# A change to a kernel

A Trainium2 kernel in Tile for eight cores. Each change is traced through the code before it is run; then its result is given, and at the end why.

## The inputs

From the reference program:

~~~python
kernel_name = 'mk_xattn_ffn_d1_seqx_r4_3c2c3c'
~~~

The reference program's inputs, by name, type and shape, before any split over the cores:

~~~text
x: bfloat16 [16, 256, 256]
ctx_1024: bfloat16 [16, 256, 256]
L0_xattn_ifgate_w: bfloat16 [16, 768]
L0_xattn_ifgate_b: bfloat16 [16]
L0_xattn_outnorm_w: bfloat16 [256]
L0_ffn_w1_w: bfloat16 [1024, 256]
L0_ffn_w1_s: bfloat16 [1024]
L0_ffn_w2_w: bfloat16 [1024, 256]
L0_ffn_w2_s: bfloat16 [1024]
L0_ffn_h1_w: bfloat16 [1024, 1024]
L0_ffn_h1_s: bfloat16 [1024]
L0_ffn_h2_w: bfloat16 [1024, 1024]
L0_ffn_h2_s: bfloat16 [1024]
L0_ffn_w3_w: bfloat16 [256, 1024]
L0_ffn_w3_s: bfloat16 [256]
~~~

## The kernel

This version passes the check below.

~~~python
import ml_dtypes
import numpy as np
import concourse.bass as bass
import concourse.tile as tile
from concourse import mybir
from concourse.replica_groups import get_cc_xor_peer_info
BF = mybir.dt.bfloat16
F32 = mybir.dt.float32
I32 = mybir.dt.int32
AF = mybir.ActivationFunctionType
ALU = mybir.AluOpType
AX = mybir.AxisListType
CORES = ("core_a", "core_b", "hbm")
GROUPS = [list(range(8))]
def input_shard_spec():
    return {
        "x": (CORES, None, None),
        "ctx_1024": (CORES, None, None),
        "L0_ffn_w1_w": (CORES, None),
        "L0_ffn_w2_w": (CORES, None),
        "L0_ffn_h1_w": (CORES, None),
        "L0_ffn_h2_w": (CORES, None),
        "L0_ffn_w3_w": (None, CORES),
        "L0_ffn_w1_s": (CORES,),
        "L0_ffn_w2_s": (CORES,),
    }
def _consts():
    k = np.arange(128)
    diag = (k[:, None] // 32 == (np.arange(132) // 33)[None, :]).astype(np.float32)
    sel = -((k[:, None] % 32 == np.arange(16)[None, :]) & (k[:, None] < 80)).astype(np.float32)
    return np.concatenate([sel, diag], axis=1).astype(ml_dtypes.bfloat16)
def kernel(tc, ins, outs):
    nc = tc.nc
    out = outs[0]
    x, ctx = ins["x"], ins["ctx_1024"]
    V, S, G, T = nc.vector, nc.scalar, nc.gpsimd, nc.tensor
    LN_SC = float(-0.5 * np.log(32.0))
    with (
        tc.tile_pool(name="sb", bufs=1) as sb,
        tc.tile_pool(name="wk", bufs=2) as wk,
        tc.tile_pool(name="psd", bufs=4, space=bass.MemoryType.PSUM) as psd,
        tc.tile_pool(name="psg", bufs=1, space=bass.MemoryType.PSUM) as psg,
        tc.tile_pool(name="psm", bufs=3, space=bass.MemoryType.PSUM) as psm,
    ):
        def mbank(shape, dt=F32):
            return psm.tile(shape, dt, name="mb", tag="mb")
        def dbank(shape, dt=F32):
            return psd.tile(shape, dt, name="db", tag="db")
        ctl = nc.inline_tensor(_consts(), name="ctl")
        x_sb = sb.tile([128, 4, 256], BF, name="x_sb")
        ctx_sb = sb.tile([128, 4, 256], BF, name="ctx_sb")
        cl = sb.tile([128, 148], BF, name="cl")
        gw = sb.tile([16, 768], BF, name="gw")
        gbias = sb.tile([128, 16], BF, name="gbias")
        w12n = sb.tile([128, 2, 256], BF, name="w12n")
        h1n = sb.tile([128, 1024], BF, name="h1n")
        h2n = sb.tile([128, 1024], BF, name="h2n")
        w3n = sb.tile([128, 2, 128], BF, name="w3n")
        scb = sb.tile([128, 4], BF, name="scb")
        hs = sb.tile([16, 128], BF, name="hs")
        onw = sb.tile([128, 256], BF, name="onw")
        S.preload_act_table_set("natural_log_exp_and_others")
        nc.sync.dma_start(out=x_sb[:], in_=x.rearrange("b (j p) d -> p (b j) d", p=128))
        nc.sync.dma_start(out=gw[:], in_=ins["L0_xattn_ifgate_w"][:, :])
        nc.sync.dma_start(out=ctx_sb[:], in_=ctx.rearrange("b (j p) d -> p (b j) d", p=128))
        nc.sync.dma_start(out=cl[:], in_=ctl[:])
        nc.sync.dma_start(out=gbias[:], in_=ins["L0_xattn_ifgate_b"][None, :].to_broadcast([128, 16]))
        nc.sync.dma_start(out=w12n[:, 0, :], in_=ins["L0_ffn_w1_w"][:, :])
        nc.sync.dma_start(out=w12n[:, 1, :], in_=ins["L0_ffn_w2_w"][:, :])
        nc.sync.dma_start(out=h1n[:], in_=ins["L0_ffn_h1_w"][:, :])
        for i, n in enumerate(("w1", "w2")):
            nc.sync.dma_start(out=scb[:, i : i + 1], in_=ins[f"L0_ffn_{n}_s"].rearrange("(p a) -> p a", a=1))
        for i, n in enumerate(("h1", "h2")):
            nc.sync.dma_start(out=hs[8 * i : 8 * i + 8, :], in_=ins[f"L0_ffn_{n}_s"].rearrange("(o p) -> o p", p=128))
        nc.sync.dma_start(out=scb[:, 2:4], in_=ins["L0_ffn_w3_s"].rearrange("(a p) -> p a", p=128))
        nc.sync.dma_start(out=h2n[:], in_=ins["L0_ffn_h2_w"][:, :])
        nc.sync.dma_start(out=w3n[:], in_=ins["L0_ffn_w3_w"].rearrange("(a p) k -> p a k", p=128))
        nc.sync.dma_start(out=onw[:], in_=ins["L0_xattn_outnorm_w"][None, :].to_broadcast([128, 256]))
        diag = cl[:, 16:148]
        sc = sb.tile([128, 4], F32, name="sc")
        hsT = sb.tile([128, 16], F32, name="hsT")
        def affine(name, dt, on, off, step, mult, base, cmp):
            t = sb.tile([128, 128], dt, name=name)
            G.memset(t[:], on)
            G.affine_select(out=t[:], in_=t[:], pattern=[[step, 128]], compare_op=cmp, fill=off, base=base, channel_multiplier=mult)
            return t[:]
        ident = affine("ident", BF, 1.0, 0.0, -1, 1, 0, ALU.is_equal)
        maskn = affine("maskn", BF, 0.0, -30000.0, 1, -1, 0, ALU.is_ge)
        upper = affine("upper", F32, 1.0, 0.0, 1, -1, 0, ALU.is_ge)
        identf = affine("identf", F32, 1.0, 0.0, -1, 1, 0, ALU.is_equal)
        last = affine("last", F32, 1.0, 0.0, 0, 1, -127, ALU.is_equal)
        def const(name, shape, dt, value):
            t = sb.tile(shape, dt, name=name)
            V.memset(t[:], value)
            return t
        onesb = const("onesb", [128, 128], BF, 1.0)
        eps5 = const("eps5", [128, 1], F32, 1e-5)
        zero1 = const("zero1", [128, 1], F32, 0.0)
        eps2 = const("eps2", [128, 1], F32, 2.5e-15)
        mhalf = const("mhalf", [128, 8], F32, -0.5)
        neg15 = const("neg15", [128, 1], F32, -15.0)
        lnsc = const("lnsc", [128, 1], F32, LN_SC)
        onesf = const("onesf", [128, 128], F32, 1.0)
        ninf = const("ninf", [16, 256], F32, -3.0e38)
        a3 = const("a3", [128, 2, 80], BF, 0.0)
        mS = const("mS", [128, 256], BF, 0.0)
        aS = const("aS", [128, 256], BF, 0.0)
        nident = sb.tile([128, 128], BF, name="nident")
        V.tensor_scalar(out=nident[:], in0=ident, scalar1=-1.0, scalar2=None, op0=ALU.mult)
        vaug = sb.tile([128, 4, 8, 33], BF, name="vaug")
        V.memset(vaug[:, :, :, 32:33], 1.0)
        w12mine = sb.tile([128, 4, 128], BF, name="w12mine")
        h1mine = sb.tile([128, 8, 128], BF, name="h1mine")
        h2mine = sb.tile([128, 8 * 128 + 256], BF, name="h2mine")
        w12all = sb.tile([128, 8, 4, 128], BF, name="w12all")
        h1all = sb.tile([128, 8, 8, 128], BF, name="h1all")
        h2all = sb.tile([128, 8, 8 * 128 + 256], BF, name="h2all")
        omine = sb.tile([128, 4, 256], BF, name="omine")
        stage = sb.tile([128, 4, 8, 256], BF, name="stage")
        E = mybir.EngineType
        with (
            tc.collective(
                replica_groups=GROUPS, shared_outs=[w12all[:], h1all[:], h2all[:], stage[:]], sems=7
            ) as cc,
        ):
            sems = cc.sems
            ms = tc.manual_schedule(engines={E.PE, E.Activation, E.DVE, E.Pool})
            ms.__enter__()
            def exchange(k, dst, src, pattern):
                inc = cc.remote_dma_broadcast_einops(dst, src, remote_sem=sems[k], repeat=pattern)
                cc.wait_inc(sems[k], inc, acquire=[dst])
            order = [(0, 0), (0, 1), (1, 0), (1, 1)]
            xT = sb.tile([128, 2, 512], BF, name="xT")
            kT = sb.tile([128, 2, 512], BF, name="kT")
            gwT = sb.tile([128, 6, 16], BF, name="gwT")
            st = sb.tile([128, 4, 6], F32, name="st")
            mv = sb.tile([128, 4, 2], F32, name="mv")
            rs = sb.tile([128, 4], F32, name="rs")
            sel = sb.tile([128, 16, 128], BF, name="sel")
            G.tensor_copy(out=sel[:], in_=cl[:, 0:16].unsqueeze(2).to_broadcast([128, 16, 128]))
            G.tensor_copy(out=sc[:, 0:2], in_=scb[:, 0:2])
            G.tensor_copy(out=vaug[:, :, :, 0:32], in_=ctx_sb[:].rearrange("p t (h e) -> p t h e", h=8))
            dps = {}
            def mask(b, i, warm=False):
                dps[b, i] = dbank([128, 2, 2, 128])[:]
                remask(dps[b, i], warm)
            def remask(dp, warm=True):
                T.matmul(out=dp, lhsT=ident, rhs=maskn.unsqueeze(1).unsqueeze(1).to_broadcast([128, 2, 2, 128]), start=True, stop=warm)
            wbs = [mbank([128, 512])]
            def warm(n):
                for _ in range(n):
                    T.matmul(out=wbs[-1][:], lhsT=onesb[:], rhs=onesb[:].unsqueeze(1).to_broadcast([128, 4, 128]), start=True, stop=True)
            warm(5)
            for g in range(2):
                px = mbank([128, 512], BF)
                for t in range(4):
                    T.transpose(out=px[:, t * 128 : t * 128 + 128], in_=x_sb[:, t, g * 128 : g * 128 + 128], identity=ident)
                S.copy(out=xT[:, g, :], in_=px[:])
            pg = psg.tile([128, 6, 16], BF, name="pg", tag="gb")
            for c in range(6):
                T.transpose(out=pg[:, c, :], in_=gw[:, c * 128 : c * 128 + 128], identity=ident[0:16, 0:16])
            for jb, (j, b) in enumerate(order):
                V.bn_stats(out=st[:, jb, :], in_=x_sb[:, 2 * b + j, :])
            V.tensor_copy(out=gwT[:], in_=pg[:])
            for jb in range(4):
                V.bn_aggr(out=mv[:, jb, :], in_=st[:, jb, :])
            for g in range(2):
                pk = mbank([128, 512], BF) if g == 0 else dbank([128, 512], BF)
                for t in range(4):
                    T.transpose(out=pk[:, t * 128 : t * 128 + 128], in_=ctx_sb[:, t, g * 128 : g * 128 + 128], identity=ident)
                if g:
                    V.tensor_copy(out=kT[:, g, :], in_=pk[:])
                else:
                    S.copy(out=kT[:, g, :], in_=pk[:])
            S.activation(out=rs[:], in_=mv[:, :, 1], func=AF.Ln, bias=eps5[:])
            S.activation(out=rs[:], in_=rs[:], func=AF.Exp, scale=-0.5)
            gx = mbank([128, 5, 16])
            for c in range(2):
                T.matmul(out=gx[:, 4, :], lhsT=onesb[:], rhs=gwT[:, c, :], start=c == 0, stop=c == 1)
            for jb, (j, b) in enumerate(order):
                tok = (b * 2 + j) * 128
                for c in range(2):
                    T.matmul(out=gx[:, jb, :], lhsT=xT[:, c, tok : tok + 128], rhs=gwT[:, c, :], start=c == 0, stop=c == 1)
            gk = mbank([128, 4, 16])
            for jb, (j, b) in enumerate(order):
                tok = (b * 2 + j) * 128
                for n, c in enumerate((2, 4, 3, 5)):
                    T.matmul(out=gk[:, jb, :], lhsT=kT[:, c % 2, tok : tok + 128], rhs=gwT[:, c, :], start=n == 0, stop=n == 3)
            gs = sb.tile([128, 4, 16], F32, name="gs")
            pkb = sb.tile([128, 4, 16], F32, name="pkb")
            q_sb = sb.tile([128, 4, 256], BF, name="q_sb")
            def qnorm(t):
                jb = 2 * (t % 2) + t // 2
                V.tensor_scalar(out=q_sb[:, t, :], in0=x_sb[:, t, :], scalar1=mv[:, jb, 0:1], scalar2=rs[:, jb : jb + 1],
                                op0=ALU.subtract, op1=ALU.mult)
            V.tensor_tensor(out=gs[:], in0=gx[:, 4:5, :].to_broadcast([128, 4, 16]),
                            in1=mv[:, :, 0:1].to_broadcast([128, 4, 16]), op=ALU.mult)
            qnorm(0)
            V.tensor_tensor(out=gs[:], in0=gx[:, 0:4, :], in1=gs[:], op=ALU.subtract)
            V.tensor_tensor(out=pkb[:], in0=gk[:], in1=gbias[:].unsqueeze(1).to_broadcast([128, 4, 16]), op=ALU.add)
            V.tensor_tensor(out=gs[:], in0=gs[:], in1=rs[:].unsqueeze(2).to_broadcast([128, 4, 16]), op=ALU.mult)
            V.tensor_tensor(out=gs[:], in0=gs[:], in1=pkb[:], op=ALU.add)
            qnorm(1)
            gr = sb.tile([128, 4, 16], F32, name="gr")
            fu = sb.tile([128, 4, 8], F32, name="fu")
            S.activation(out=gs[:], in_=gs[:], func=AF.Exp, scale=2.0 / 15.0)
            S.activation(out=gs[:], in_=gs[:], func=AF.Ln, bias=1.0)
            S.activation(out=gr[:], in_=gs[:], func=AF.Exp, scale=-1.0)
            S.activation(out=fu[:], in_=gr[:, :, 8:16], func=AF.Exp, scale=30.0, bias=neg15[:])
            S.activation(out=fu[:], in_=fu[:], func=AF.Ln, bias=1.0)
            def apart(b, i, stop=False):
                for j in range(2):
                    T.matmul(out=dps[b, i][:, :, j, :], lhsT=aS[:, j * 128 : j * 128 + 128],
                             rhs=sel[:, 8 * b + i : 8 * b + i + 5 : 4, :], start=False, stop=stop and j == 1)
            def mpart(b, i, stop=False):
                for g in range(2):
                    T.matmul(out=dps[b, i][:, g, :, :], lhsT=sel[:, 8 * b + 4 * g + i, :], rhs=mS[:], start=False, stop=stop and g == 1)
            Ss = sb.tile([128, 4, 512], BF, name="Ss")
            s1 = {}
            def scores(b, i):
                sp = dbank([128, 2, 2, 128]) if b else mbank([128, 2, 2, 128])
                sl = slice(32 * i, 32 * i + 32)
                for g in range(2):
                    for j in range(2):
                        tok = (2 * b + j) * 128
                        T.matmul(out=sp[:, g, j, :], lhsT=kT[sl, g, tok : tok + 128], rhs=qT[sl, g, tok : tok + 128],
                                 start=True, stop=True)
                s1[b, i] = sp[:].rearrange("p g j t -> p (g j t)")
            def qtrans(b):
                pq = dbank([128, 2, 256], BF) if b else mbank([128, 2, 256], BF)
                for j in range(2):
                    for g in range(2):
                        T.transpose(out=pq[:, g, j * 128 : j * 128 + 128], in_=q_sb[:, 2 * b + j, g * 128 : g * 128 + 128], identity=ident)
                return pq
            qT = sb.tile([128, 2, 512], BF, name="qT")
            mask(0, 0)
            mask(0, 1)
            mask(0, 2, True)
            pq = qtrans(0)
            V.tensor_copy(out=qT[:, :, 0:256], in_=pq[:])
            pwh = dbank([128, 8, 128], BF)
            for k in range(8):
                T.transpose(out=pwh[:, k, :], in_=h1n[:, k * 128 : k * 128 + 128], identity=ident)
            scores(0, 0)
            S.copy(out=Ss[:, 0, :], in_=s1[0, 0])
            scores(0, 1)
            S.copy(out=Ss[:, 1, :], in_=s1[0, 1])
            scores(0, 2)
            S.copy(out=Ss[:, 2, :], in_=s1[0, 2])
            qnorm(2)
            qnorm(3)
            for m in range(2):
                V.tensor_scalar(out=w12n[:, m, :], in0=w12n[:, m, :], scalar1=sc[:, m : 1 + m], scalar2=None, op0=ALU.mult)
            gb = psg.tile([128, 512], F32, name="gb", tag="gb")
            lp, a0, mp, aT = gb[:, 0:32], gb[:, 64:80], gb[:, 96:128], gb[0:16, 128:384]
            fuf = fu[:].rearrange("p a h -> p (a h)")
            T.matmul(out=lp, lhsT=upper, rhs=fuf, start=True, stop=False)
            T.matmul(out=lp[:, 16:32], lhsT=onesf[:], rhs=fuf[:, 0:16], start=False, stop=True)
            scores(0, 3)
            S.copy(out=Ss[:, 3, :], in_=s1[0, 3])
            aa = sb.tile([128, 32], F32, name="aa")
            aaj = aa[:].rearrange("p (j h) -> p j h", j=2)
            ar = sb.tile([128, 2, 16], F32, name="ar")
            V.scalar_tensor_tensor(out=a3[:, :, 0:16].rearrange("p j (b h) -> p j b h", b=2),
                                   in0=gr[:, :, 0:8].rearrange("p (j b) h -> p j b h", b=2), scalar=-30.0,
                                   in1=lp.rearrange("p (j b h) -> p j b h", j=2, b=2), op0=ALU.mult, op1=ALU.add)
            V.scalar_tensor_tensor(out=aa[:].rearrange("p (a h) -> p a h", h=8), in0=gr[:, :, 0:8], scalar=-30.0,
                                   in1=lp.rearrange("p (a h) -> p a h", h=8), op0=ALU.mult, op1=ALU.add)
            V.tensor_tensor(out=ar[:], in0=aaj, in1=a3[:, :, 0:16], op=ALU.subtract)
            V.tensor_copy(out=a3[:, :, 32:48], in_=ar[:])
            V.tensor_tensor(out=a3[:, :, 64:80], in0=ar[:], in1=a3[:, :, 32:48], op=ALU.subtract)
            for j in range(2):
                T.transpose(out=aT[:, j * 128 : j * 128 + 128], in_=aa[:, 16 * j : 16 * j + 16], identity=identf)
            V.tensor_tensor_scan(out=mS[0:16, :], data0=aT, data1=ninf[:], initial=-3.0e38, op0=ALU.max, op1=ALU.max)
            pw = mbank([128, 4, 128], BF)
            for m in range(2):
                for k in range(2):
                    T.transpose(out=pw[:, 2 * m + k, :], in_=w12n[:, m, k * 128 : k * 128 + 128], identity=ident)
            pa = mbank([80, 2, 128])
            for j in range(2):
                T.matmul(out=pa[:, j, :], lhsT=a3[:, j, :], rhs=nident[:], start=True, stop=True)
            remask(dps[0, 2], False)
            S.copy(out=aS[0:80, :], in_=pa[:].rearrange("p j t -> p (j t)"))
            S.copy(out=w12mine[:], in_=pw[:])
            exchange(0, w12all[:], w12mine[:], "R p k f -> S p R k f")
            V.tensor_copy(out=h1mine[:], in_=pwh[:])
            exchange(1, h1all[:], h1mine[:], "R p k f -> S p R k f")
            G.tensor_copy(out=sc[:, 2:4], in_=scb[:, 2:4])
            for a in range(2):
                G.tensor_scalar(out=w3n[:, a, :], in0=w3n[:, a, :], scalar1=sc[:, 2 + a : 3 + a], scalar2=None, op0=ALU.mult)
            Ds, Ps = {}, {}
            def decay(b, i):
                dd = wk.tile([128, 512], BF, name="dd", tag=f"dd{i}")
                S.activation(out=dd[:], in_=dps[b, i].rearrange("p g j t -> p (g j t)"), func=AF.Exp, bias=lnsc[:])
                Ds[b, i] = dd
            def weigh(b, i):
                src = s1[b, i] if b else Ss[:, i, :]
                pp = wk.tile([128, 2, 2, 128], BF, name="pp", tag=f"pp{i}")
                V.tensor_tensor(out=pp[:].rearrange("p g j t -> p (g j t)"), in0=src, in1=Ds[b, i][:], op=ALU.mult)
                Ps[b, i] = pp
            mpart(0, 0)
            apart(0, 0, True)
            decay(0, 0)
            mpart(0, 1)
            apart(0, 1, True)
            decay(0, 1)
            T.matmul(out=a0, lhsT=mS[0:16, 127:128].to_broadcast([16, 128]), rhs=ident[0:16, 0:16], start=True, stop=True)
            for j in range(2):
                T.matmul(out=mp[:, 16 * j : 16 * j + 16], lhsT=mS[0:16, j * 128 : j * 128 + 128], rhs=ident[0:16, 0:16], start=True, stop=True)
            mT = sb.tile([128, 32], F32, name="mT")
            V.tensor_copy(out=mT[:], in_=mp)
            ee = sb.tile([128, 64], F32, name="ee")
            V.tensor_tensor(out=ee[:, 0:16], in0=aa[:, 0:16], in1=a0, op=ALU.subtract)
            V.scalar_tensor_tensor(out=ee[:, 16:32], in0=a0, scalar=LN_SC, in1=mT[:, 16:32], op0=ALU.add, op1=ALU.subtract)
            V.scalar_tensor_tensor(out=ee[:, 32:64], in0=lp, scalar=-15.0, in1=mT[:], op0=ALU.add, op1=ALU.subtract)
            S.activation(out=ee[:], in_=ee[:], func=AF.Exp)
            mpart(0, 2)
            apart(0, 2, True)
            decay(0, 2)
            mask(0, 3)
            mpart(0, 3)
            apart(0, 3, True)
            decay(0, 3)
            weigh(0, 0)
            weigh(0, 1)
            weigh(0, 2)
            gain = sb.tile([128, 256], BF, name="gain")
            qs = sb.tile([128, 2, 256], BF, name="qs")
            qsT = sb.tile([128, 2, 2, 128], BF, name="qsT")
            vws = []
            def stateweights(b):
                vw = wk.tile([128, 8, 33], BF, name="vw", tag="vw")
                G.tensor_tensor(out=vw[:], in0=vaug[:, 2 * b, :, :],
                                in1=ee[:, 8 * b : 8 * b + 8].unsqueeze(2).to_broadcast([128, 8, 33]), op=ALU.mult)
                vws.append(vw)
                G.tensor_tensor(out=qs[:, b, :].rearrange("p (h e) -> p h e", h=8), in0=q_sb[:, 2 * b + 1, :].rearrange("p (h e) -> p h e", h=8),
                                in1=ee[:, 16 + 8 * b : 24 + 8 * b].unsqueeze(2).to_broadcast([128, 8, 32]), op=ALU.mult)
            def qstrans(b):
                pq = (dbank if b else mbank)([128, 2, 128], BF)
                for g in range(2):
                    T.transpose(out=pq[:, g, :], in_=qs[:, b, g * 128 : g * 128 + 128], identity=ident)
                S.copy(out=qsT[:, b], in_=pq[:])
            stateweights(0)
            def h2_transposes():
                pw = psg.tile([128, 8, 128], BF, name="ph2", tag="gb")
                for k in range(8):
                    T.transpose(out=pw[:, k, :], in_=h2n[:, k * 128 : k * 128 + 128], identity=ident)
                return pw
            x1 = sb.tile([128, 4, 256], F32, name="x1")
            x1h = sb.tile([128, 4, 256], BF, name="x1h")
            xn = sb.tile([128, 4, 256], BF, name="xn")
            xnT = sb.tile([128, 2, 512], BF, name="xnT")
            num = sb.tile([128, 4, 8, 33], BF, name="num")
            hh = sb.tile([128, 4, 256], BF, name="hh")
            ng = sb.tile([128, 4, 256], BF, name="ng")
            mss, cbds, opb, sqs, dns, fs, s2s, m2s, rss = {}, {}, {}, {}, {}, {}, {}, {}, {}
            def state(b, bank):
                cp = bank([128, 2, 132])
                for g in range(2):
                    T.matmul(out=cp[:, g, :], lhsT=ctx_sb[:, 2 * b, g * 128 : g * 128 + 128],
                             rhs=vws[b][:, 4 * g : 4 * g + 4, :].rearrange("p h e -> p (h e)"), start=True, stop=True)
                cbd = wk.tile([128, 2, 132], BF, name="cbd", tag="cbd")
                V.tensor_tensor(out=cbd[:], in0=cp[:], in1=diag.unsqueeze(1).to_broadcast([128, 2, 132]), op=ALU.mult)
                cbds[b] = cbd
            def pv(t, bank):
                b, j = divmod(t, 2)
                op = bank([128, 8, 33])
                if j:
                    for g in range(2):
                        T.matmul(out=op[:, 4 * g : 4 * g + 4, :], lhsT=qsT[:, b, g, :], rhs=cbds[b][:, g, :], start=g == 0, stop=False)
                for h in range(8):
                    g, i = h // 4, h % 4
                    T.matmul(out=op[:, h, :], lhsT=Ps[b, i][:, g, j, :], rhs=vaug[:, t, h, :], start=j == 0, stop=j == 0 or h == 7)
                opb[t] = op
            def numer(t):
                sq = wk.tile([128, 8, 32], F32, name="sq", tag="sq")
                S.activation(out=sq[:], in_=opb[t][:, :, 0:32], func=AF.Square, scale=float(32.0**-0.5))
                S.copy(out=num[:, t], in_=opb[t][:])
                sqs[t] = sq
            def gained(t):
                G.tensor_tensor(out=ng[:, t, :].rearrange("p (h e) -> p h e", h=8), in0=num[:, t, :, 0:32],
                                in1=gain[:].rearrange("p (h e) -> p h e", h=8), op=ALU.mult)
            def denom(t):
                b, j = divmod(t, 2)
                em = ee[:, 32 + 16 * j + 8 * b : 40 + 16 * j + 8 * b]
                dn = wk.tile([128, 8], F32, name="dn", tag="dn")
                V.scalar_tensor_tensor(out=dn[:], in0=opb[t][:, :, 32], scalar=-1.0, in1=em, op0=ALU.mult, op1=ALU.max)
                dns[t] = dn
            def denom2(t):
                dn = dns[t]
                V.tensor_tensor(out=dn[:], in0=dn[:], in1=opb[t][:, :, 32], op=ALU.max)
            def denom3(t):
                dn = dns[t]
                V.scalar_tensor_tensor(out=dn[:], in0=dn[:], scalar=1e-4, in1=dn[:], op0=ALU.add, op1=ALU.mult)
            def meansq(t):
                ms = wk.tile([128, 8], F32, name="ms", tag="ms")
                V.tensor_reduce(out=ms[:], in_=sqs[t][:], axis=AX.X, op=ALU.add)
                mss[t] = ms
            def fsum(t):
                ms = mss[t]
                f = wk.tile([128, 8], F32, name="f", tag="f")
                V.scalar_tensor_tensor(out=f[:], in0=dns[t][:], scalar=1e-6, in1=ms[:], op0=ALU.mult, op1=ALU.add)
                fs[t] = f
            def headnorm(t):
                f = fs[t]
                if t < 2:
                    S.activation(out=f[:], in_=f[:], func=AF.Ln, bias=eps2[:])
                    S.activation(out=f[:], in_=f[:], func=AF.Exp, scale=-0.5)
                else:
                    G.tensor_scalar(out=f[:], in0=f[:], scalar1=2.5e-15, scalar2=None, op0=ALU.add)
                    G.tensor_tensor(out=f[:], in0=f[:], in1=mhalf[:], op=ALU.pow)
            def heads(t):
                V.tensor_tensor(out=hh[:, t, :].rearrange("p (h e) -> p h e", h=8), in0=ng[:, t, :].rearrange("p (h e) -> p h e", h=8),
                                in1=fs[t][:].unsqueeze(2).to_broadcast([128, 8, 32]), op=ALU.mult)
            def addx(t):
                V.tensor_tensor(out=x1h[:, t, :], in0=hh[:, t, :], in1=x_sb[:, t, :], op=ALU.add)
            def stats(t):
                s2 = wk.tile([128, 6], F32, name="s2", tag="s2")
                V.bn_stats(out=s2[:], in_=x1h[:, t, :])
                s2s[t] = s2
            def aggr(t):
                m2 = wk.tile([128, 2], F32, name="m2", tag="m2")
                V.bn_aggr(out=m2[:], in_=s2s[t][:])
                r = wk.tile([128, 1], F32, name="r", tag="r")
                if t < 1:
                    S.activation(out=r[:], in_=m2[:, 1:2], func=AF.Ln, bias=eps5[:])
                    S.activation(out=r[:], in_=r[:], func=AF.Exp, scale=-0.5)
                else:
                    G.tensor_scalar(out=r[:], in0=m2[:, 1:2], scalar1=1e-5, scalar2=None, op0=ALU.add)
                    G.tensor_tensor(out=r[:], in0=r[:], in1=mhalf[:, 0:1], op=ALU.pow)
                m2s[t] = m2[:, 0:1]
                rss[t] = r[:]
            def residual(t0):
                heads(t0)
                addx(t0)
                heads(t0 + 1)
                stats(t0)
                addx(t0 + 1)
                aggr(t0)
                stats(t0 + 1)
                aggr(t0 + 1)
            def x1full(t):
                G.tensor_tensor(out=x1[:, t, :], in0=hh[:, t, :], in1=x_sb[:, t, :], op=ALU.add)
            pts = {}
            def xnorm(t):
                b, j = divmod(t, 2)
                V.tensor_scalar(out=xn[:, t, :], in0=x1h[:, t, :], scalar1=m2s[t],
                                scalar2=rss[t], op0=ALU.subtract, op1=ALU.mult)
                pt = mbank([128, 2, 128], BF) if t < 2 else dbank([128, 2, 128], BF)
                for g in range(2):
                    T.transpose(out=pt[:, g, :], in_=xn[:, t, g * 128 : g * 128 + 128], identity=ident)
                pts[t] = pt
            def xcopy(t):
                V.tensor_copy(out=xnT[:, :, t * 128 : t * 128 + 128], in_=pts[t][:])
            hA = sb.tile([128, 2, 8, 256], BF, name="hA")
            hB = sb.tile([128, 2, 8, 256], BF, name="hB")
            hC = sb.tile([128, 2, 8, 256], BF, name="hC")
            def gbank(shape, dt=F32):
                return psg.tile(shape, dt, name="zg", tag="gb")
            zz = {}
            def layer1(b, j, hf, b1, b2):
                z1, z2 = b1([128, 4, 128]), b2([128, 4, 128])
                tok = 256 * b + 128 * j
                for m, z in ((0, z1), (1, z2)):
                    for oi in range(4):
                        for k in range(2):
                            T.matmul(out=z[:, oi, :], lhsT=w12all[:, 4 * hf + oi, 2 * m + k, :],
                                     rhs=xnT[:, k, tok : tok + 128], start=k == 0, stop=k == 1)
                zz[b, j, hf] = z1, z2
            def glu(b, j, hf):
                z1, z2 = zz[b, j, hf]
                sg = wk.tile([128, 4, 128], BF, name="sg", tag=f"sg{hf}")
                S.activation(out=sg[:], in_=z1[:], func=AF.Silu)
                V.tensor_tensor(out=hA[:, b, 4 * hf : 4 * hf + 4, j * 128 : j * 128 + 128], in0=z2[:], in1=sg[:], op=ALU.mult)
            def hidden_mm(src, wt, b, p, z, ks=range(8), sl=slice(0, 256)):
                for oi in range(2):
                    for k in ks:
                        T.matmul(out=z[:, oi, sl], lhsT=wt(2 * p + oi, k), rhs=src[:, b, k, sl], start=k == 0, stop=k == 7)
            def gelu(layer, dst, z, b, p, sl=slice(0, 256), ois=range(2), zsl=None):
                for oi in ois:
                    o = 2 * p + oi
                    S.activation(out=dst[:, b, o, sl], in_=z[:, oi, zsl or sl], func=AF.Gelu, scale=hsT[:, 8 * layer + o : 8 * layer + o + 1])
            def wt1(o, k):
                return h1all[:, o, k, :]
            def wt2(o, k):
                return h2all[:, o, k * 128 : k * 128 + 128]
            def final_mm(t, z, ks):
                b, j = divmod(t, 2)
                for k in ks:
                    T.matmul(out=z[:], lhsT=hC[:, b, k, j * 128 : j * 128 + 128], rhs=h2all[:, k, 1024:1280], start=k == 0, stop=k == 7)
            def final(t, z):
                V.tensor_tensor(out=omine[:, t, :], in0=z[:], in1=x1[:, t, :], op=ALU.add)
            def hidden2_tile(j, p, split=False):
                z = dbank([128, 2, 128])
                for oi in range(2):
                    for k in range(8):
                        T.matmul(out=z[:, oi, :], lhsT=wt2(2 * p + oi, k), rhs=hB[:, 1, k, j * 128 : j * 128 + 128], start=k == 0, stop=k == 7)
                    if split:
                        gelu(1, hC, z, 1, p, TS[j], (oi,), slice(0, 128))
                        if oi == 0:
                            z = dbank([128, 2, 128])
                if not split:
                    gelu(1, hC, z, 1, p, TS[j], range(2), slice(0, 128))
            TS = (slice(0, 128), slice(128, 256))
            G.tensor_scalar(out=gain[:], in0=onw[:], scalar1=1.0, scalar2=None, op0=ALU.add)
            pq = qtrans(1)
            state(0, mbank)
            pw3 = dbank([128, 272], BF)
            for k in range(2):
                T.transpose(out=pw3[:, k * 128 : k * 128 + 128], in_=w3n[:, k, :], identity=ident)
            T.transpose(out=pw3[:, 256:272], in_=hs[:], identity=ident[0:16, 0:16])
            weigh(0, 3)
            S.copy(out=qT[:, :, 256:512], in_=pq[:])
            qstrans(0)
            mask(1, 0)
            pv(0, mbank)
            pv(1, mbank)
            mpart(1, 0)
            apart(1, 0, True)
            ph2 = h2_transposes()
            numer(0)
            numer(1)
            meansq(0)
            denom(0)
            denom2(0)
            gained(0)
            denom3(0)
            denom(1)
            fsum(0)
            headnorm(0)
            gained(1)
            meansq(1)
            denom2(1)
            denom3(1)
            heads(0)
            fsum(1)
            S.copy(out=h2mine[:, 1024:1280], in_=pw3[:, 0:256])
            headnorm(1)
            addx(0)
            V.tensor_copy(out=hsT[:], in_=pw3[:, 256:272])
            stats(0)
            aggr(0)
            heads(1)
            addx(1)
            tiny = wk.tile([128, 1], F32, name="tiny", tag="tiny")
            S.activation(out=tiny[:], in_=zero1[:], func=AF.Silu)
            for i in range(1, 4):
                mask(1, i)
                mpart(1, i)
                apart(1, i, True)
            xnorm(0)
            stats(1)
            xcopy(0)
            aggr(1)
            V.tensor_copy(out=h2mine[:, 0:1024], in_=ph2[:].rearrange("p k f -> p (k f)"))
            exchange(2, h2all[:], h2mine[:], "R p f -> S p R f")
            stateweights(1)
            layer1(0, 0, 0, mbank, mbank)
            layer1(0, 0, 1, mbank, gbank)
            xnorm(1)
            xcopy(1)
            glu(0, 0, 0)
            glu(0, 0, 1)
            layer1(0, 1, 0, mbank, mbank)
            glu(0, 1, 0)
            layer1(0, 1, 1, mbank, gbank)
            glu(0, 1, 1)
            x1full(0)
            x1full(1)
            S.preload_act_table_set("natural_log_exp_and_others")
            za = [mbank([128, 2, 256]), mbank([128, 2, 256])]
            for i in range(4):
                decay(1, i)
            gelu0 = wk.tile([128, 1], F32, name="tiny", tag="tiny")
            S.activation(out=gelu0[:], in_=zero1[:], func=AF.Gelu)
            for j in range(2):
                for p in range(2):
                    hidden_mm(hA, wt1, 0, p, za[p], sl=TS[j])
            state(1, dbank)
            qstrans(1)
            scores(1, 0)
            scores(1, 1)
            za.append(mbank([128, 2, 256]))
            hidden_mm(hA, wt1, 0, 2, za[2], sl=TS[0])
            scores(1, 2)
            for i in range(3):
                weigh(1, i)
            hidden_mm(hA, wt1, 0, 2, za[2], sl=TS[1])
            scores(1, 3)
            weigh(1, 3)
            for p in range(3):
                gelu(0, hB, za[p], 0, p)
            za.append(gbank([128, 2, 256]))
            hidden_mm(hA, wt1, 0, 3, za[3])
            gelu(0, hB, za[3], 0, 3)
            pv(2, dbank)
            pv(3, dbank)
            numer(2)
            numer(3)
            for t in (2, 3):
                denom(t)
                meansq(t)
                denom2(t)
                denom3(t)
                fsum(t)
                headnorm(t)
                gained(t)
            residual(2)
            x1full(2)
            x1full(3)
            zb = [mbank([128, 2, 256]), mbank([128, 2, 256])]
            for oi in range(2):
                for ks in (range(6), range(6, 8)):
                    for p in range(2):
                        for k in ks:
                            T.matmul(out=zb[p][:, oi, :], lhsT=wt2(2 * p + oi, k), rhs=hB[:, 0, k, :], start=k == 0, stop=k == 7)
            gelu(1, hC, zb[0], 0, 0)
            gelu(1, hC, zb[1], 0, 1)
            for p in (2, 3):
                z = mbank([128, 2, 256])
                hidden_mm(hB, wt2, 0, p, z)
                gelu(1, hC, z, 0, p)
                xnorm(p)
                xcopy(p)
            for j in range(2):
                for hf in range(2):
                    layer1(1, j, hf, dbank, dbank)
                    glu(1, j, hf)
            zs = [mbank([128, 256]), mbank([128, 256])]
            for t in range(2):
                final_mm(t, zs[t], range(8))
                final(t, zs[t])
            for p in range(4):
                z = dbank([128, 2, 256])
                if p < 3:
                    hidden_mm(hA, wt1, 1, p, z)
                    gelu(0, hB, z, 1, p)
                else:
                    for j in range(2):
                        hidden_mm(hA, wt1, 1, p, z, sl=TS[j])
                        gelu(0, hB, z, 1, p, TS[j])
            for p in range(4):
                hidden2_tile(0, p)
            hidden2_tile(1, 0)
            zs = [mbank([128, 256]), mbank([128, 256])]
            final_mm(2, zs[0], range(8))
            final(2, zs[0])
            hidden2_tile(1, 1)
            hidden2_tile(1, 2)
            hidden2_tile(1, 3, True)
            final_mm(3, zs[1], range(8))
            final(3, zs[1])
            ms.__exit__(None, None, None)
            for arm in tc.SwitchCoreId([E.Pool, E.SP]):
                rank = arm.logical % 8
                root = arm.logical - rank
                for t in range(4):
                    if rank:
                        peer = get_cc_xor_peer_info(arm.logical, rank, node_id_4=arm.node_id_4)
                        cc.remote_dma(stage[:, t, rank, :], omine[:, t, :], remote_sem=sems[3 + t], pid=peer.peer_pid,
                                      routing_id=peer.peer_routing_id, dma_engine_mask=peer.peer_dma_mask)
                    else:
                        inc = sum(get_cc_xor_peer_info(root + r, r, node_id_4=arm.node_id_4).peer_dma_mask.bit_count() for r in range(1, 8))
                        cc.wait_inc(sems[3 + t], inc, acquire=[stage[:, t]])
                for t in range(4):
                    if not rank:
                        rows = out.rearrange("(r b) (j p) d -> (b j) p r d", b=2, p=128)[t]
                        nc.sync.dma_start(out=rows[:, 0, :], in_=omine[:, t, :])
                        nc.sync.dma_start(out=rows[:, 1:8, :], in_=stage[:, t, 1:8, :])
~~~

## The check

Each version is built for the chip and then run in the instruction-level simulator with its race detector on. The run must end, and the outputs must be finite and agree with the reference within bounds. A version can fail by a data race, a semaphore race, a deadlock, NaN or inf, wrong values, a read of memory that it has not written, or a refusal by the build. The simulator fills memory that was never written with NaN and refuses most reads of bytes that still belong to an earlier tile. Tile gives a tile its slot at its first write; tiles of one tag take their slots in the order in which the code first writes them, while other ready work may be reordered; a deadlock over slots is found when the kernel is built.

## Change 1, to the kernel above

~~~diff
--- before.py
+++ after.py
@@ -446,7 +446,7 @@
                 b, j = divmod(t, 2)
                 V.tensor_scalar(out=xn[:, t, :], in0=x1h[:, t, :], scalar1=m2s[t],
                                 scalar2=rss[t], op0=ALU.subtract, op1=ALU.mult)
-                pt = mbank([128, 2, 128], BF) if t < 2 else dbank([128, 2, 128], BF)
+                pt = mbank([128, 2, 128], BF) if t < 1 else dbank([128, 2, 128], BF)
                 for g in range(2):
                     T.transpose(out=pt[:, g, :], in_=xn[:, t, g * 128 : g * 128 + 128], identity=ident)
                 pts[t] = pt
@@ -458,7 +458,7 @@
             def gbank(shape, dt=F32):
                 return psg.tile(shape, dt, name="zg", tag="gb")
             zz = {}
-            def layer1(b, j, hf, b1, b2):
+            def layer1(b, j, hf, b1, b2, between=None):
                 z1, z2 = b1([128, 4, 128]), b2([128, 4, 128])
                 tok = 256 * b + 128 * j
                 for m, z in ((0, z1), (1, z2)):
@@ -466,6 +466,8 @@
                         for k in range(2):
                             T.matmul(out=z[:, oi, :], lhsT=w12all[:, 4 * hf + oi, 2 * m + k, :],
                                      rhs=xnT[:, k, tok : tok + 128], start=k == 0, stop=k == 1)
+                    if between and not m:
+                        between()
                 zz[b, j, hf] = z1, z2
             def glu(b, j, hf):
                 z1, z2 = zz[b, j, hf]
@@ -556,10 +558,9 @@
             exchange(2, h2all[:], h2mine[:], "R p f -> S p R f")
             stateweights(1)
             layer1(0, 0, 0, mbank, mbank)
-            layer1(0, 0, 1, mbank, gbank)
-            xnorm(1)
+            layer1(0, 0, 1, mbank, gbank, lambda: xnorm(1))
+            glu(0, 0, 0)
             xcopy(1)
-            glu(0, 0, 0)
             glu(0, 0, 1)
             layer1(0, 1, 0, mbank, mbank)
             glu(0, 1, 0)
@@ -571,32 +572,35 @@
             za = [mbank([128, 2, 256]), mbank([128, 2, 256])]
             for i in range(4):
                 decay(1, i)
-            gelu0 = wk.tile([128, 1], F32, name="tiny", tag="tiny")
-            S.activation(out=gelu0[:], in_=zero1[:], func=AF.Gelu)
-            for j in range(2):
-                for p in range(2):
-                    hidden_mm(hA, wt1, 0, p, za[p], sl=TS[j])
+            tiny = wk.tile([128, 1], F32, name="tiny", tag="tiny")
+            S.activation(out=tiny[:], in_=zero1[:], func=AF.Silu)
+            for p in range(2):
+                hidden_mm(hA, wt1, 0, p, za[p], sl=TS[0])
+            hidden_mm(hA, wt1, 0, 0, za[0], sl=TS[1])
+            scores(1, 0)
+            weigh(1, 0)
+            hidden_mm(hA, wt1, 0, 1, za[1], sl=TS[1])
+            scores(1, 1)
+            weigh(1, 1)
+            scores(1, 2)
+            weigh(1, 2)
+            gelu(0, hB, za[0], 0, 0)
+            za.append(mbank([128, 2, 256]))
+            hidden_mm(hA, wt1, 0, 2, za[2], sl=TS[0])
+            scores(1, 3)
+            weigh(1, 3)
             state(1, dbank)
             qstrans(1)
-            scores(1, 0)
-            scores(1, 1)
-            za.append(mbank([128, 2, 256]))
-            hidden_mm(hA, wt1, 0, 2, za[2], sl=TS[0])
-            scores(1, 2)
-            for i in range(3):
-                weigh(1, i)
+            gelu(0, hB, za[1], 0, 1)
             hidden_mm(hA, wt1, 0, 2, za[2], sl=TS[1])
-            scores(1, 3)
-            weigh(1, 3)
-            for p in range(3):
-                gelu(0, hB, za[p], 0, p)
-            za.append(gbank([128, 2, 256]))
-            hidden_mm(hA, wt1, 0, 3, za[3])
-            gelu(0, hB, za[3], 0, 3)
             pv(2, dbank)
             pv(3, dbank)
             numer(2)
             numer(3)
+            gelu(0, hB, za[2], 0, 2)
+            za.append(gbank([128, 2, 256]))
+            hidden_mm(hA, wt1, 0, 3, za[3])
+            gelu(0, hB, za[3], 0, 3)
             for t in (2, 3):
                 denom(t)
                 meansq(t)
@@ -639,6 +643,7 @@
                     for j in range(2):
                         hidden_mm(hA, wt1, 1, p, z, sl=TS[j])
                         gelu(0, hB, z, 1, p, TS[j])
+                        z = dbank([128, 2, 256]) if j == 0 else None
             for p in range(4):
                 hidden2_tile(0, p)
             hidden2_tile(1, 0)
~~~

### Trace

1. Hunks in order.
 - `xnorm`: the tile `pt` for t = 1 moves from pool `psm` (tag `mb`, 3 slots) to `psd` (tag `db`, 4 slots).
 - `layer1`: a new argument `between`, called after the m = 0 matmuls (into z1) and before the m = 1 matmuls (into z2).
 - Call site: `xnorm(1)` now runs inside `layer1(0, 0, 1, mbank, gbank, ...)`; `glu(0, 0, 0)` goes ahead of `xcopy(1)`.
 - Block after the decays: the `tiny` activation becomes Silu instead of Gelu; `hidden_mm`, `scores`, `weigh`, `gelu`, `state`, `qstrans` and `pv` are reordered. Tags `mb`, `db`, `gb`.
 - Hidden layer for b = 1, p = 3: a fresh `db` tile for the second token half; `z` ends as None.

2. The pt move. Facts first: `tc.tile_pool(name="psd", bufs=4, ...)` gives tag `db` four slots. Who holds them when `xnorm(1)` is met? `mask(b, i)` runs `dps[b, i] = dbank([128, 2, 2, 128])[:]`, a full bank of 512 fp32. For b = 1 the writes are `mask(1, 0)`, before `pv(0, mbank)`, then `for i in range(1, 4): mask(1, i); mpart(1, i); apart(1, i, True)`, just before `xnorm(0)`. That is four `db` tiles: (1,0), (1,1), (1,2), (1,3).

3. Could the four be placed at all? The earlier `db` tiles are the b = 0 masks (read by `decay(0, i)`), the `pq` of `qtrans(1)` (read by `S.copy(out=qT[:, :, 256:512]...)`) and `pw3` (read by `S.copy(out=h2mine[:, 1024:1280]...)` and `V.tensor_copy(out=hsT[:]...)`). All those readers stand before the loop over i = 1..3. So all four masks for b = 1 get slots, and these occupy the whole pool.

4. When are they released? The only reader of `dps[1, i]` is `decay(1, i)`: `S.activation(out=dd[:], in_=dps[b, i]...)`. Its calls stand in `for i in range(4): decay(1, i)`, after `glu(0, 1, 1)`, after `S.preload_act_table_set(...)` and after the creation of `za`. Nothing between the masks and that loop reads these tiles.

5. Where does the new `pt` want its slot? `layer1(0, 0, 1, ...)` writes z1 with eight matmuls, then calls `xnorm(1)`, whose condition `t < 1` is false for t = 1. So `pt = dbank([128, 2, 128], BF)`, first written by `T.transpose(out=pt[:, g, :], ...)`. That is the fifth `db` tile while four are live. The write on the tensor queue must wait for a decay.

6. Can a decay run ahead? `tc.manual_schedule(engines={E.PE, E.Activation, E.DVE, E.Pool})` encloses the section, so the written order is taken to hold on those engines. Its implementation is not printed. On Activation the order after this point is Silu of `glu(0,0,0)`, Silu of `glu(0,0,1)`, Silu of `glu(0,1,0)`, Silu of `glu(0,1,1)`, then the decays.
 - Silu (0,0,0): its z1 was written before `pt`; it runs.
 - Silu (0,0,1): its z1 was written before `between()`; it runs.
 - Silu (0,1,0): its z1 comes from `layer1(0, 1, 0, ...)`, which stands behind the blocked transpose on the tensor queue. It also reads `xnT[:, k, 128:256]`, which only `xcopy(1)` writes, from that same `pt`.

7. The loop is therefore: transpose into `pt` waits for a `db` slot; a slot waits for `decay(1, 0)`; that decay stands behind Silu (0,1,0) on Activation; Silu (0,1,0) waits for matmuls of `layer1(0, 1, 0)`; those wait for `xnT` from `xcopy(1)`, which waits for the transpose. The cycle is closed. In the version before, `pt` for t = 1 came from `mb`, and `xnorm(1)` stood after `layer1(0, 0, 1)`; its slot depended on a reader that the tensor queue had already fed.

8. Could another `db` slot be free through a smaller tile? The tag fixes the slots at four, and PSUM tiles are padded to a bank, so a 512-byte `pt` takes a whole slot. Pools total 4 + 1 + 3 = 8 banks, so nothing is spare.

9. The `mb` and `gb` sides at the same place. z1 and z2 of (0,0,0) and z1 of (0,0,1) take three `mb` slots; their forerunner `pt` of t = 0 is read by `xcopy(0)` earlier. z2 of (0,0,1) takes `gb` after `ph2`, which `V.tensor_copy(out=h2mine[:, 0:1024]...)` releases earlier. No trouble here. Keeping `pt` in `mb` would have met a full pool too, because `glu(0, 0, 0)` follows; that shows why the tile was moved, not that a `db` slot exists.

10. The reordered block, with the decays taken as done. `scores(1,0)` to `scores(1,3)` take four `db` slots, each read by the `weigh` next to it; `state(1, dbank)` then reuses the first. `za[2]` takes the third `mb` slot, with (0,1,*) read by the glus. `za[3]` takes `gb`, whose z2 of (0,1,1) was read by `glu(0,1,1)`. The weights and the hA slices read are written earlier. `gelu(0, hB, za[2], 0, 2)` follows both token halves. The order holds.

11. The Silu `tiny`: the tag has two slots and the tile is never read. A Gelu follows, and the Trainium skill's ScalarE page says that the back end puts a table load before each activation that needs one. Values are not touched.

12. The fresh z for p = 3: first trip matmuls and gelu use `TS[0]` of one tile; the second trip uses `TS[1]` of another, and each gelu reads only columns written in its own tile. The final None is never used, since `hidden2_tile` makes its own z. This one is sound.

13. Weighing. The only fault found is the fifth `db` tile, and it does not hang on timing: with written order kept on Activation and the tensor engine, no schedule escapes it. The remaining uncertainty is whether the builder could pull `decay(1, 0)` ahead of the glus, which the name `manual_schedule` speaks against. The forecast is a deadlock over slots of tag `db`, found when the kernel is built.

Verdict before the run: it deadlocks (chance of passing: 5 in 100).

### Result

The version deadlocked.

~~~text
concourse.bass_interp.DeadlockException: Deadlock detected!
Tile db_607 (needed by I-608, InstMatmult from kernel.py::451) is waiting for a slot of tag 'db' (without tag= or offset=, a tile's tag is its name) of pool 'psd' (bufs=4); all of that tag's slots are held by db_464, db_542, db_548, db_554.
If the tiles on a line above must be live at the same time, raise bufs= for their tag or give some of them another tag.
Core 0, ins I-609, InstMatmult from kernel.py::451 deadlocked waiting for instruction I-608, InstMatmult from kernel.py::451 to start in instruction I-609
Core 0, ins I-610, InstMatmult from kernel.py::467 deadlocked waiting for instruction I-609, InstMatmult from kernel.py::451 to start in instruction I-610
Core 0, ins I-611, InstMatmult from kernel.py::467 deadlocked waiting for instruction I-610, InstMatmult from kernel.py::467 to start in instruction I-611
Core 0, ins I-612, InstMatmult from kernel.py::467 deadlocked waiting for instruction I-611, InstMatmult from kernel.py::467 to start in instruction I-612
Core 0, ins I-615, InstMatmult from kernel.py::467 deadlocked waiting for instruction I-614, InstMatmult from kernels/tile_own_6
~~~

## Trying a fix

Steps 5 to 7 found it: `db_607`, needed by I-608 at line 451, is `pt` of `xnorm(1)`; `db_464`, `db_542`, `db_548` and `db_554` are the four b = 1 masks. `pt` needs a slot released before the decays, which `mb` gives through Silu (0,0,0).

~~~diff
--- before.py
+++ after.py
@@ -447,5 +447,5 @@
                 V.tensor_scalar(out=xn[:, t, :], in0=x1h[:, t, :], scalar1=m2s[t],
                                 scalar2=rss[t], op0=ALU.subtract, op1=ALU.mult)
-                pt = mbank([128, 2, 128], BF) if t < 1 else dbank([128, 2, 128], BF)
+                pt = mbank([128, 2, 128], BF) if t < 2 else dbank([128, 2, 128], BF)
                 for g in range(2):
                     T.transpose(out=pt[:, g, :], in_=xn[:, t, g * 128 : g * 128 + 128], identity=ident)
~~~

In `mb`, `pt` takes the slot of z1 of (0,0,0). Its only reader is the Silu of `glu(0, 0, 0)`, which needs no later tensor work, so the wait ends, as in the passing version. `mb` is full at that point, but no cycle forms. The z2 matmuls behind the transposes use `gb`, already released. The later reordering has not been reached by a run; recounting its `db`, `mb` and `gb` tiles shows no loop, though a hidden fault there remains possible. Chance of passing: 90 in 100.

The patched version passed the check.

The pass confirms that the slot cycle is gone and that the rest of change 1 builds and runs; the patched version was not run on a chip. It cures the fault. It gives up the `db` slot for `pt` at t = 1, so the transposes, and the z2 matmuls behind them, wait for the Silu of (0,0,0). Writing `mask(1, 3)`, with the `mpart(1, 3)` and `apart(1, 3, True)` that write into its tile, after `xcopy(1)` is another place to mend, untested.

## Why change 1 failed

The rule comes from the code (the slots of a tag and the written order in `tc.manual_schedule`) and from the message (all slots held): a tile cannot wait for a slot whose reader stands, on its own engine, behind work that needs that tile. Before the change, `t < 2` kept this tile in `mb`, whose oldest holder is freed by a reader with all its inputs already written.

On a chip. The build stops while the instructions are being ordered, so no program exists and nothing reaches a chip.

The trace in hindsight. The forecast was right, by the true cause. Steps 5 to 7 decided it; step 8 rightly found 4 + 1 + 3 = 8 banks and no spare.

Step 3 is false where it lists "the earlier `db` tiles": it omits `pk` for g = 1 and `pwh`. Both are read earlier, by the copies into `kT` and `h1mine`, so the slots are free all the same.

Step 9 names only `pt` of t = 0 as forerunner of the three `mb` tiles. The other two are the tiles of `pv(0, mbank)` and `pv(1, mbank)`, read earlier by `numer`, `denom` and `denom2`, so its finding of no trouble stands.

Step 9's "that shows why the tile was moved" is a guess. The `mb` pool is full there, but z1 of (0, 0, 0) leaves with its Silu, and the patched version passes with the tile in `mb`.

Step 6 rested on the unprinted `manual_schedule`; the result agrees with it. The deadlock did not test the soundness claimed in steps 10 to 12. The patched version keeps those hunks and passes, which bears them out together, though no run tested one alone.

To carry over. When a tile is moved to another pool tag, count the tiles of that tag whose last use is still to come at its first write. If they fill the slots, check whether the last use that would free a slot waits, through its inputs or through its place on its own engine, for work that needs the moved tile.
